# A change to a kernel

A Trainium2 kernel in raw Bass. Each change is traced through the code before it is run; then its result is given, and at the end why.

## The inputs

From the reference program:

~~~python
kernel_name = 'mk_flamingo_gated_d1_seqx_r2_73ea10'
~~~

The reference program's inputs, by name, type and shape:

~~~text
x: float32 [4, 1024, 512]
ctx_2048: float32 [4, 1024, 1024]
mask_BxS2_fk1: float32 [4, 1024]
g_xattn: float32 [1]
g_ffn: float32 [1]
L0_xattn_W_src: float32 [1024, 1024]
L0_xattn_b_src: float32 [1024]
L0_xattn_W_tgt: float32 [512, 512]
L0_xattn_b_tgt: float32 [512]
L0_xattn_W_out: float32 [512, 1024]
L0_xattn_b_out: float32 [512]
L0_ffn_w1: float32 [2048, 512]
L0_ffn_conv_w: float32 [2048, 1, 3]
L0_ffn_conv_b: float32 [2048]
L0_ffn_w2: float32 [512, 2048]
~~~

## The kernel

This version passes the check below. Parts that the changes do not touch are left out, as marked.

~~~python
from contextlib import ExitStack
import concourse.bass as bass
from concourse import mybir
F32 = mybir.dt.float32
F32R = mybir.dt.float32r
BF16 = mybir.dt.bfloat16
ALU = mybir.AluOpType
ACT = mybir.ActivationFunctionType
AX = mybir.AxisListType
P = 128
B, S, D, SRC = 4, 1024, 512, 1024
H, HD = 8, 64
HID = 2048
NT = S // P
KD, KS, KH = D // P, SRC // P, HID // P
CH = 512
NCH = B * S // CH
CT = CH // P
PAIRS = H // 2
MAGIC = 12582912.0
MASKED = -(2.0 ** 120)
LN_EPS = 1e-5
ds = bass.ds
NP = 6
def flamingo_gated_block(nc, x, ctxT, mask, mask_cols, g_x, g_f, wsT, bk_cols, b_v, wtT, bq_cols, woT, b_out,
                         w1T, conv_w, conv_b, w2T, ident_d, sum_d, ones_d, out):
    kd = nc.dram_tensor("k_split", (B * PAIRS, 2, P, S), F32).ap()
    qd = nc.dram_tensor("q_split", (B * PAIRS, 2, P, S), F32).ap()
    vd = nc.dram_tensor("v_full", (B * S, D), F32).ap()
    md = nc.dram_tensor("row_max", (B * PAIRS, 16, 2, P), F32).ap()
    base_d = nc.dram_tensor("base", (B * S, D), F32).ap()
    x2_d = nc.dram_tensor("x2", (B * S, D), F32).ap()
    xi_d = nc.dram_tensor("x_int", (B * S, D), BF16).ap()
    w1q_d = nc.dram_tensor("w1_ternary", (D, HID), BF16).ap()
    w2q_d = nc.dram_tensor("w2_ternary", (HID, D), BF16).ap()
    with ExitStack() as ctx:
        used = {"at": 16512}
        def sb(name, shape, dt):
            size = 2 if dt == BF16 else 4
            for n in shape[1:]:
                size *= n
            t = nc.alloc_sbuf_tensor_at(name, shape, dt, offset=used["at"])
            used["at"] += (size + 31) // 32 * 32
            return t
        def sem(name):
            return ctx.enter_context(nc.semaphore(name))
        ps = ctx.enter_context(nc.psum_tensor("ps", [P, 8, 512], F32))
        ident = sb("ident", [P, P], F32)
# ... lines 49 to 60 left out
        convw = sb("convw", [P, KH, 3], F32)
        convb = sb("convb", [P, KH], F32)
# ... lines 63 to 66 left out
        PERSIST = used["at"]
        wsh = sb("wsh", [P, KS, 2 * D], F32R)
        wsl = sb("wsl", [P, KS, 2 * D], F32R)
        WSTAGE = used["at"]
# ... lines 71 to 76 left out
        TOP_AB = used["at"]
# ... lines 78 to 89 left out
        TOP_A = used["at"]
        CRAW = (229344 - 4 * KS * CH) // 32 * 32
# ... lines 92 to 96 left out
        CHL = used["at"]
        chl = sb("chl", [P, 2, KS, CH], F32R)
        CHUNK_END = used["at"]
# ... lines 100 to 107 left out
        w1q = sb("w1q", [P, KD, HID], BF16)
        w2q = sb("w2q", [P, KH, D], BF16)
        TOP_W = used["at"]
        SLOT = 4 * KS * CH
        VV = CHL + 4 * KD * CH
# ... lines 113 to 134 left out
        XN = used["at"]
# ... lines 136 to 162 left out
        D_SMALL = XN + 4 * NT * D + 8 * S
        used["at"] = TOP_W
        hT = sb("hT", [P, NT, HID], F32)
        xi = sb("xi", [P, NT, D], BF16)
        DIAG = used["at"]
        diag = sb("diag", [P, NT, P], F32)
        assert used["at"] <= TOP_AB + SLOT
        used["at"] = DIAG - 2 * NT * D
        h_third = sb("h_third", [P, S], F32)
        last_tap = [sb("last_tap0", [P, S], F32), sb("last_tap1", [P, S], F32)]
        used["at"] = TOP_AB + SLOT
        gp = sb("gp", [P, 3, S + 2], F32)
        assert used["at"] <= CHL
        used["at"] = CHL
        xiT = sb("xiT", [P, KD, S], BF16)
        used["at"] = VV
        h_first = sb("h_first", [P, 2, S], F32)
        h = [h_first[:, 0], h_first[:, 1], h_third[:]]
        used["at"] = CHL + SLOT
        x2 = sb("x2t", [P, NT, D], F32)
        used["at"] = XN
# ... lines 184 to 194 left out
        row = sb("row", [P, S], F32)
# ... lines 196 to 251 left out
        dve_free5 = sem("dve_free5")
# ... lines 253 to 260 left out
        pe_st = sem("pe_st")
        pe_pv = sem("pe_pv")
        pe_z = sem("pe_z")
        pe_y = sem("pe_y")
        sp_xn_in = sem("sp_xn_in")
        sp_x2_in = sem("sp_x2_in")
        sp_out = sem("sp_out")
        sp_tick = sem("sp_tick")
        dve_tick = sem("dve_tick")
        dve_ln = sem("dve_ln")
        act_ln = sem("act_ln")
        dve_d = sem("dve_d")
        act_d = sem("act_d")
        pe_xt = sem("pe_xt")
        pe_row = sem("pe_row")
        pe_h = sem("pe_h")
        pool_tap = sem("pool_tap")
        pe_ct = sem("pe_ct")
        pe_ht = sem("pe_ht")
        pe_o = sem("pe_o")
        block = ctx.enter_context(nc.Block())
        AF_DVE = {name: i + 1 for i, name in enumerate([f"stat{j}" for j in range(CT)] + [f"aggr{j}" for j in range(CT)] + ["rstd"]
                                                       + [f"ln{j}" for j in range(CT)])}
        AF_DVE_N = len(AF_DVE)
        A_DVE = {}
# ... lines 286 to 291 left out
        A_DVE_N = n
        A_ACT = {name: i + 1 for i, name in enumerate([f"th{k}" for k in range(KD)] + [f"qh{m}" for m in range(PAIRS)])}
        A_ACT_N = len(A_ACT)
        B_DVE = {}
# ... lines 296 to 301 left out
        B_DVE_N = n
        B_ACT = {name: i + 1 for i, name in enumerate([f"kh{m}" for m in range(PAIRS)]
                                                      + [f"vh{j}" for j in range(CT)])}
        B_ACT_N = len(B_ACT)
        NG, UNITS, LEAD = B * PAIRS, 16 * B * PAIRS, 22
        LAST = 2 * NG - 1
        ZBLK = {4 * blk + 6: blk for blk in range(LAST)} | {4 * LAST + 4: LAST}
        TURNS = {8 * g - 3: g for g in range(1, NG)}
        YS = {32 * (b + 1) + i: [(b, i)] for b in range(B - 1) for i in range(NT)}
        YS[131] = [(B - 1, i) for i in range(NT)]
        MACROS = 132
        DIRECT = UNITS - NT // 2
        use4, use5, inv = {}, {}, {}
# ... lines 315 to 332 left out
                use5["y", b, i] = len(use5)
        def first_bank(n):
            return 4 if n >= LEAD else 4 + 2 * (n % 2) if n < K_PART else 2 * (n % 2)
        def turn_bank(g):
            return 4 if g else 0
        K_PART = 10
        K_UNITS = {(m, part): 3 * m + part - 2 for m in range(PAIRS) for part in range(3) if m or part == 2}
        V_UNITS = {(0, 3): 10, (0, 6): 11, (0, 8): 12, (1, 3): 13, (1, 6): 14, (1, 8): 15,
                   (2, 5): 16, (2, 7): 17, (2, 8): 18, (3, 3): 19, (3, 6): 20, (3, 8): 21}
        def y_bank(b, i):
            return 4 if b == B - 1 and i % 2 else 5
        def heads(n):
            of_both = (0, dve_free4, use4["a", n]), (1, dve_free5, use5["b", n])
            return of_both[::-1] if (n - LEAD) // 2 in YS else of_both
        def added(u):
            return 7 * (u // NT) + max(1, u % NT)
        def counts(names):
            return {name: i + 1 for i, name in enumerate(names)}, len(names)
        LC_DVE, LC_DVE_N = counts([f"stat{i}" for i in range(NT)] + [f"aggr{i}" for i in range(NT)] + ["rstd", "neg", "nmr"]
                                  + [f"am{i}" for i in range(NT)] + ["amc", "rec", "asc", "adq"])
        LC_ACT, LC_ACT_N = counts(["std"] + [f"n{i}" for i in range(NT)]
                                  + [f"{w}{i - (w == 'c')}" for i in range(NT + 1) for w in ("r", "c")
                                     if not (w == "r" and i == NT) and not (w == "c" and i == 0)])
        LN_DVE, LN_DVE_N = counts([f"stat{i}" for i in range(NT)] + [f"aggr{i}" for i in range(NT)] + ["rstd"]
# ... lines 357 to 359 left out
        LN_ACT, LN_ACT_N = counts(["row"] + [f"xT{i}" for i in range(NT // 2)])
        D_DVE, D_DVE_N = counts(["g0", "g1"]
# ... lines 362 to 366 left out
        D_ACT, D_ACT_N = counts(["c1_0", "c2_0", "c1_1", "c2_1"]
# ... lines 368 to 385 left out
        N_SPLIT = len(splits)
        N_FAST = 4
        POOL_B, POOL_ALL = 2 * KS, 2 * (N_SPLIT - N_FAST)
        def stage(i, like):
            t = wstage[:, i % 2, :]
            return t.rearrange("p (k o) -> p k o", k=2) if len(like.shape) == 3 else t
        @block.sync
        def _(sp):
            def load_x(c, slot):
                sp.dma_start(xa[:, slot], x[ds(c * CH, CH), :].rearrange("(j p) d -> p j d", p=P)).then_inc(sp_xa[slot], 16)
            def load_split(i):
                if 2 <= i < N_FAST + 2:
                    sp.wait_ge(dve_wl, i - 1)
                elif i >= 2:
                    sp.wait_ge(pool_split, 2 * (i - 1 - N_FAST))
                sp.dma_start(stage(i, splits[i][0]), splits[i][0]).then_inc(sp_wstage[i % 2], 16)
# ... lines 402 to 418 left out
            def a_stores(b, half):
                c = b * 2 + half
                for m in range(PAIRS):
                    sl = m % 2
                    sp.wait_ge(act_a, c * A_ACT_N + A_ACT[f"qh{m}"])
                    sp.wait_ge(dve_a, c * A_DVE_N + A_DVE[f"ql{m}"])
                    for w, t in ((0, kqh), (1, kql)):
                        sp.dma_start(qd[b * PAIRS + m, w, :, half * CH:(half + 1) * CH], t[:, sl, :].bitcast(F32)).then_inc(sp_q_out[sl], 16)
                sp.wait_ge(dve_a, c * A_DVE_N + A_DVE[f"base{CT - 1}"])
            def a_loads(b, half):
                c = b * 2 + half
                if half == 0:
                    sp.dma_start(maskb[:], mask[ds(b, 1), 0:CH].broadcast_to([P, CH])).then_inc(sp_maska, 16)
                else:
                    sp.dma_start(maskb[:], mask[ds(b, 1), CH:S].broadcast_to([P, CH])).then_inc(sp_maska, 16)
                for i, src in enumerate((w1_flat, w2_flat)):
                    sp.dma_start(wraw[:, i, :], src[ds(c * P, P), :]).then_inc(sp_wraw, 16)
# ... lines 436 to 450 left out
            def load_craw(b, half):
                sp.dma_start(craw[:], ctxT[ds(b, 1), :, half * CH:(half + 1) * CH].rearrange("a (k p) s -> p (a k) s", p=P)).then_inc(sp_craw, 16)
            def load_maskb(b, half):
                sp.dma_start(maskb[:], mask[ds(b, 1), half * CH:(half + 1) * CH].broadcast_to([P, CH])).then_inc(sp_maskk, 16)
            def load_wraw(c):
                for i, src in enumerate((w1_flat, w2_flat)):
                    sp.dma_start(wraw[:, i, :], src[ds(c * P, P), :]).then_inc(sp_wraw2, 16)
            def load_qk(g):
                sp.dma_start(qh[g % 3][:].bitcast(F32), qd[g, 0]).then_inc(sp_qk[g % 3], 16)
                sp.dma_start(kh[g % 3][:].bitcast(F32), kd[g, 0]).then_inc(sp_qk[g % 3], 16)
            def load_lo(g):
                sp.dma_start(ql[g % 2][:].bitcast(F32), qd[g, 1]).then_inc(sp_lo[g % 2], 16)
                sp.dma_start(kl[g % 2][:].bitcast(F32), kd[g, 1]).then_inc(sp_lo[g % 2], 16)
            def load_vv(g):
                b, m = g // PAIRS, g % PAIRS
                sp.dma_start(vv[g % 2][:], vd[b * S:(b + 1) * S, m * P:(m + 1) * P].rearrange("(j p) d -> p j d", p=P)).then_inc(sp_vv[g % 2], 16)
            def load_mrow(b):
                sp.dma_start(mbias[:, b % 2, :], mask[b:b + 1, :].broadcast_to([P, S])).then_inc(sp_mrow[b % 2], 16)
            def max_out(g):
                sp.wait_ge(dve_free4, use4["t", g] + 1)
                sp.dma_start(md[g], (mt if g else mt0)[:].bitcast(F32)).then_inc(sp_max_out, 16)
            def max_rows(g):
                sp.wait_ge(sp_max_out, 16 * (g + 1))
                if g < 2:
                    sp.wait_ge(pool_zero, 5)
                for e in range(2):
                    sp.dma_start(maug[g % 2][64 * e:64 * e + 2, :].bitcast(F32).rearrange("w (i t) -> w i t", t=P),
                                 md[g, 8 * e:8 * e + 8].rearrange("i w t -> w i t")).then_inc(sp_maug[g % 2], 16)
# ... lines 479 to 547 left out
            def store_x2(b):
                sp.wait_ge(dve_free5, use5["y", b, NT - 1] + 1)
                sp.dma_start(x2_d[b * S:(b + 1) * S, :].rearrange("(j p) d -> p j d", p=P), bx[:]).then_inc(sp_x2_out, 16)
            def load_xi(b):
                sp.wait_ge(sp_xi_out, 16 * (b + 1))
                sp.dma_start(xi[:], xi_d[b * S:(b + 1) * S, :].rearrange("(j p) d -> p j d", p=P)).then_inc(sp_xi_in, 16)
            def load_xn(b):
                sp.dma_start(xn[:], x2_d[ds(b * S, S), :].rearrange("(j p) d -> p j d", p=P)).then_inc(sp_xn_in, 16)
# ... lines 556 to 592 left out
            def load_x2(b):
                sp.dma_start(x2[:], x2_d[b * S:(b + 1) * S, :].rearrange("(j p) d -> p j d", p=P)).then_inc(sp_x2_in, 16)
            load_x2(0)
            load_xn(B - 1)
            for b in range(B):
                if b + 1 < B - 1:
                    sp.wait_ge(pe_ct, (b + 1) * KH)
                    sp.wait_ge(pool_tap, (b + 1) * KH)
                    load_xi(b + 1)
                sp.wait_ge(dve_d, (b + 1) * D_DVE_N)
                sp.dma_start(out[b * S:(b + 1) * S, :].rearrange("(j p) d -> p j d", p=P), x2[:]).then_inc(sp_out, 16)
                sp.wait_ge(sp_out, 16 * (b + 1))
# ... lines 605 to 607 left out
        def _(pool):
            for i in range(N_FAST, N_SPLIT):
                _, hi, lo = splits[i]
                pool.wait_ge(sp_wstage[i % 2], 16 * (i // 2 + 1))
                nc.gpsimd.tensor_copy(hi, stage(i, hi)).then_inc(pool_split, 1)
                pool.wait_ge(pool_split, 2 * (i - N_FAST) + 1)
                nc.gpsimd.tensor_tensor(lo, stage(i, hi), hi.bitcast(F32), ALU.subtract).then_inc(pool_split, 1)
            pool.wait_ge(dve_cl, NCH * KS)
            nc.gpsimd.memset(nmt[:], 0.0).then_inc(pool_zero, 1)
            nc.gpsimd.memset(aug1[:].bitcast(F32), 0.0).then_inc(pool_zero, 1)
            pool.wait_ge(pe_bv, (NCH - 1) * CT + 8)
            for i in range(2):
                nc.gpsimd.memset(maug[i][:].bitcast(F32), 0.0).then_inc(pool_zero, 1)
            pool.wait_ge(pool_zero, 4)
            nc.gpsimd.memset(aug1[0:2, :].bitcast(F32), 1.0)
            nc.gpsimd.memset(aug1[64:66, :].bitcast(F32), 1.0).then_inc(pool_zero, 1)
            for blk in range(2 * NG):
                for j in range(1, NT if blk < LAST else NT // 2):
                    pool.wait_ge(act_p, 8 * blk + j + 1)
                    if j == 1:
                        if blk >= 2:
                            pool.wait_ge(pe_z, blk - 1)
                        first = pr[:, 8 * blk % NP, :]
                    else:
                        pool.wait_ge(pool_acc, 7 * blk + j - 1)
                        first = acc[:, blk % 2, :]
                    nc.gpsimd.tensor_tensor(acc[:, blk % 2, :], first, pr[:, (8 * blk + j) % NP, :], ALU.add).then_inc(pool_acc, 1)
            with pool.Fori(0, B) as b:
                for j in range(KH):
                    pool.wait_ge(act_d, b * D_ACT_N + D_ACT[f"c2_{j}"])
                    nc.gpsimd.tensor_tensor(h[j % 3], h[j % 3], last_tap[j % 2][:], ALU.add).then_inc(pool_tap, 1)
        def act_ln_std(act, b):
            act.wait_ge(dve_ln, LN_DVE[f"aggr{NT - 1}"])
            act.activation(rs2[:, 0, :], mv2[:, :, 1], ACT.Sqrt, bias=eps).then_inc(act_std2, 1)
        def act_ln_row(act, b):
            act.wait_ge(pe_row, b + 1)
            act.activation(row[:], ps[:, 2:4, :].rearrange("p a t -> p (a t)"), ACT.Copy).then_inc(act_ln, 1)
        def act_ln_turned(act, b, u):
            act.wait_ge(pe_xt, b * (NT // 2) + u + 1)
            act.activation(xiT[:, :, u * 2 * P:(u + 1) * 2 * P].rearrange("p k (j t) -> p j k t", j=2),
                           ps[:, 2 + u % 2, :].bitcast(BF16).rearrange("p (j k t) -> p j k t", k=KD, j=2), ACT.Copy).then_inc(act_ln, 1)
        def c_act(act):
            def exp(u):
                blk, j = u // NT, u % NT
                act.wait_ge(pe_st, u + 1)
                if u >= NP:
                    act.wait_ge(pe_pv, u - NP + 1)
                    act.wait_ge(pool_acc, added(u - NP))
                act.activation(pr[:, u % NP, :], ps[:, 2 * (u % 2):2 * (u % 2) + 2, :].rearrange("p a t -> p (a t)"), ACT.Exp,
                               bias=mcol[:, (u // 64) * NT + j:(u // 64) * NT + j + 1], scale=1.0 / HD ** 0.5).then_inc(act_p, 1)
            def upper(blk):
                b, m, t = blk // 8, blk % 8 // 2, blk % 2
                act.wait_ge(dve_un, blk + 1)
                if b:
                    act.wait_ge(pe_y, 8 * (b - 1) + 4 * t + 4)
                act.activation(uh[:, m, t * CH:(t + 1) * CH], un[:, blk % 2, :], ACT.Copy).then_inc(act_uh, 1)
            act.wait_ge(dve_mbias, 2)
            act.wait_ge(dve_b, NCH * B_DVE_N)
            act.wait_ge(act_b, NCH * B_ACT_N)
            def layer_norm(b, k):
                an, dn = b * LC_ACT_N, b * LC_DVE_N
                if k == 10:
                    act.wait_ge(dve_lc, dn + LC_DVE[f"aggr{NT - 1}"])
                    act.activation(rs2[:, 0, :], mv2[:, :, 1], ACT.Sqrt, bias=eps).then_inc(act_lc, 1)
                if 12 <= k < 12 + NT:
                    i = k - 12
                    act.wait_ge(dve_lc, dn + LC_DVE["nmr"])
                    act.activation(lnx[:, i, :], bx[:, i, :], ACT.Identity, bias=nmr[:, i:i + 1],
                                   scale=rs2[:, 1, i:i + 1]).then_inc(act_lc, 1)
                if 22 <= k < 22 + NT:
                    i = k - 22
                    act.wait_ge(dve_lc, dn + LC_DVE["asc"])
                    act.activation(lnx[:, i, :], lnx[:, i, :], ACT.Identity, bias=magic, scale=asc[:, i:i + 1]).then_inc(act_lc, 1)
                if 23 <= k < 23 + NT:
                    i = k - 23
                    act.wait_ge(act_lc, an + LC_ACT[f"r{i}"])
                    if i == 0 and b:
                        act.wait_ge(sp_xi_out, 16 * b)
                    act.activation(xic[:, i, :], lnx[:, i, :], ACT.Copy, bias=-MAGIC).then_inc(act_lc, 1)
# ... lines 687 to 703 left out
        def _(act):
            def std(c):
                act.wait_ge(dve_af, c * AF_DVE_N + AF_DVE[f"aggr{CT - 1}"])
                act.activation(rstd[:, 0, :], mv[:, :, 1], ACT.Sqrt, bias=eps).then_inc(act_std, 1)
# ... lines 708 to 724 left out
            def weight_hi(i):
                act.wait_ge(sp_wstage[i % 2], 16 * (i // 2 + 1))
                act.activation(splits[i][1], stage(i, splits[i][1]), ACT.Copy).then_inc(act_wh, 1)
# ... lines 728 to 739 left out
            def split_hi(c, slot):
                act.wait_ge(sp_craw, c * 16 + 16)
                act.wait_ge(pe_bv, c * CT + 4)
                for k in range(KS):
                    act.activation(chh[:, slot, k, :], craw[:, k, :], ACT.Copy).then_inc(act_ch, 1)
            def b_chunk(b, half, last):
                c = b * 2 + half
                if not last:
                    split_hi(c + 1, 1 - half)
                for m in range(PAIRS):
                    act.wait_ge(dve_b, c * B_DVE_N + B_DVE[f"k{m}"])
                    act.wait_ge(sp_k_out[m % 2], c * 64 + 32 * (m // 2) + 32)
                    act.activation(kqh[:, m % 2, :], kq[:, m % 2, :], ACT.Copy).then_inc(act_b, 1)
                for j in range(CT):
                    act.wait_ge(dve_b, c * B_DVE_N + B_DVE[f"v{j}"])
                    act.wait_ge(sp_v_out[j % 2], c * 32 + 16 * (j // 2) + 16)
                    act.activation(vst[:, j % 2, :], vf[:], ACT.Copy, scale=maskc[:, ds(c * CT + j, 1)]).then_inc(act_b, 1)
            act.wait_ge(pe_aq, NCH * PAIRS)
            split_hi(0, 0)
# ... lines 759 to 767 left out
            for half in range(2):
                b_chunk(B - 1, half, half == 1)
            c_act(act)
            def ffn(b, nxt):
                dn, an = b * D_DVE_N, b * D_ACT_N
                def taps(j):
                    act.wait_ge(dve_d, dn + D_DVE[f"g{j}"])
                    if j >= 3:
                        act.wait_ge(pe_ct, b * KH + j - 2)
                    act.activation(h[j % 3], gp[:, j % 3, 1:S + 1], ACT.Identity, bias=convb[:, j:j + 1],
                                   scale=convw[:, j, 1:2]).then_inc(act_d, 1)
                    if j >= 2:
                        act.wait_ge(pool_tap, b * KH + j - 1)
                    act.activation(last_tap[j % 2][:], gp[:, j % 3, 2:S + 2], ACT.Copy, scale=convw[:, j, 2:3]).then_inc(act_d, 1)
                def integers(i):
                    if i == 0:
                        for part, cols in (("a", slice(0, HID // 2)), ("", slice(HID // 2, HID))):
                            act.wait_ge(dve_d, dn + D_DVE["sc0" + part])
                            act.activation(hi8[:, 0, cols], hT[:, 0, cols], ACT.Copy, bias=-MAGIC).then_inc(act_d, 1)
                        return
                    act.wait_ge(dve_d, dn + D_DVE[f"sc{i}"])
                    if i >= 2:
                        act.wait_ge(pe_ht, b * (NT + 1) + i)
                    act.activation(hi8[:, i % 2, :], hT[:, i, :], ACT.Copy, bias=-MAGIC).then_inc(act_d, 1)
                taps(0)
                taps(1)
                for j in range(KH):
                    if j + 2 < KH:
                        taps(j + 2)
                    act.wait_ge(pe_ct, b * KH + j + 1)
                    act.activation(hT[:, :, j * P:(j + 1) * P], ps[:, 4 + 2 * (j % 2):6 + 2 * (j % 2), :].rearrange("p a (i t) -> p (a i) t", t=P),
                                   ACT.Silu).then_inc(act_d, 1)
                integers(0)
                for i in range(NT):
                    if i == 0:
                        for t in range(2):
                            if t:
                                integers(1)
                            act.wait_ge(pe_ht, b * (NT + 1) + t + 1)
                            act.activation(hq[:, 0, 8 * t:8 * t + 8].rearrange("p j t -> p (j t)"), ps[:, 4 + t, :].bitcast(BF16),
                                           ACT.Copy).then_inc(act_d, 1)
                        continue
                    if i + 1 < NT:
# ... lines 811 to 814 left out
                    act.activation(hq[:, i % 2].rearrange("p j t -> p (j t)"),
                                   ps[:, 4 + 2 * (i % 2):6 + 2 * (i % 2), :].rearrange("p a t -> p (a t)").bitcast(BF16), ACT.Copy).then_inc(act_d, 1)
                    if b == B - 2 and i == 1:
                        act_ln_std(act, b + 1)
# ... lines 819 to 825 left out
        def ln_stat(dve, b, i):
            if i == 0:
                dve.wait_ge(sp_xn_in, 16)
            dve.bn_stats(st2[:, i, :], xn[:, i, :]).then_inc(dve_ln, 1)
        def dve_diagonal(dve, b):
            dve.tensor_tensor(diag[:], ident[:].unsqueeze(1).broadcast_to([P, NT, P]),
                              adq[:, b, :].unsqueeze(2).broadcast_to([P, NT, P]), ALU.mult).then_inc(dve_diag, 1)
        def ln_steps(dve, b):
            def done(name):
                dve.wait_ge(dve_ln, LN_DVE[name])
            def stats(i0):
                for i in range(i0, i0 + 4):
                    ln_stat(dve, b, i)
            def aggregate():
                for i in range(NT):
                    done(f"stat{i}")
                    dve.sem_inc(dve_tick, 1)
                    dve.bn_aggr(mv2[:, i, :], st2[:, i, :]).then_inc(dve_ln, 1)
            def normal():
                dve.wait_ge(act_std2, 1)
                dve.reciprocal(rs2[:, 1, :], rs2[:, 0, :]).then_inc(dve_ln, 1)
                done("rstd")
                for i in range(NT):
                    dve.tensor_scalar(xn[:, i, :], xn[:, i, :], mv2[:, i, 0:1], rs2[:, 1, i:i + 1], ALU.subtract, ALU.mult).then_inc(dve_ln, 1)
            def maxes(i0):
                for i in range(i0, i0 + 4):
                    done(f"ln{i}")
                    dve.tensor_reduce(amax[:, i:i + 1], xn[:, i, :], AX.X, ALU.max, apply_absolute_value=True).then_inc(dve_ln, 1)
            def scales():
                done(f"am{NT - 1}")
                dve.tensor_scalar(amax[:], amax[:], 1e-5, None, ALU.max).then_inc(dve_ln, 1)
                done("amc")
                dve.reciprocal(asc[:], amax[:]).then_inc(dve_ln, 1)
                done("rec")
                dve.tensor_scalar(asc[:], asc[:], 127.0, None, ALU.mult).then_inc(dve_ln, 1)
                dve.tensor_scalar(adq[:, b, :], amax[:], deq1, None, ALU.mult).then_inc(dve_ln, 1)
                done("adq")
                dve_diagonal(dve, b)
            def integers(i0):
                for i in range(i0, i0 + 4):
                    dve.tensor_scalar(xn[:, i, :], xn[:, i, :], asc[:, i:i + 1], MAGIC, ALU.mult, ALU.add).then_inc(dve_ln, 1)
                    done(f"xr{i}")
                    dve.tensor_scalar(xi[:, i, :], xn[:, i, :], MAGIC, None, ALU.subtract).then_inc(dve_ln, 1)
# ... lines 869 to 888 left out
        def dve_bias(dve, b):
            dve.wait_ge(sp_mrow[b % 2], 16 * (b // 2 + 1))
            dve.tensor_scalar(mbias[:, b % 2, :], mbias[:, b % 2, :], 0.0, MASKED, ALU.is_equal, ALU.mult).then_inc(dve_mbias, 1)
            dve.wait_ge(dve_mbias, b + 1 + (b > 0))
        def dve_rows(dve, g):
            dve.wait_ge(pe_mt, g + 1)
            if g:
                dve.wait_ge(sp_max_out, 16 * g)
            parts = mt if g else mt0
            dve.tensor_copy(parts[:, 0, :], ps[0:16, turn_bank(g), 0:P]).then_inc(dve_inv, 1)
            dve.wait_ge(dve_inv, inv["row", g])
            dve.tensor_tensor(parts[:, 1, :], ps[0:16, turn_bank(g), 0:P], parts[:, 0, :].bitcast(F32), ALU.subtract).then_inc(dve_free4, 1)
        def c_dve(dve):
            def sums(blk):
                dve.wait_ge(pe_z, blk + 1)
                dve.transpose(zt[:], ps[:, 4, :]).then_inc(dve_free4, 1)
            def inverse(blk):
                dve.wait_ge(dve_free4, use4["z", blk] + 1)
                dve.reciprocal(zr[:], zt[:].rearrange("p (a r) -> p a r", r=32)[:, :, 0]).then_inc(dve_inv, 1)
                dve.wait_ge(dve_inv, inv["r", blk])
                dve.transpose(rb[:].rearrange("p (a r) -> p a r", r=32), zr[:].unsqueeze(2).broadcast_to([P, 16, 32])).then_inc(dve_inv, 1)
            def normal(blk):
                dve.wait_ge(dve_inv, inv["t", blk])
                dve.wait_ge(pe_pv, 8 * blk + 8)
                if blk >= 2:
                    dve.wait_ge(dve_ul, blk - 1)
                dve.tensor_tensor(un[:, blk % 2, :], ps[:, 6 + blk % 2, :], rb[:], ALU.mult).then_inc(dve_un, 1)
            def lower(blk):
                m, t = blk % 8 // 2, blk % 2
                dve.wait_ge(act_uh, blk + 1)
                dve.tensor_tensor(ul[:, m, t * CH:(t + 1) * CH], un[:, blk % 2, :], uh[:, m, t * CH:(t + 1) * CH].bitcast(F32),
                                  ALU.subtract).then_inc(dve_ul, 1)
            def finish(b, i):
                if i == 0:
                    dve.wait_ge(sp_bx, 16 * (b + 1))
                dve.wait_ge(pe_y, b * NT + i + 1)
                dve.scalar_tensor_tensor(out=bx[:, i, :], in0=ps[:, y_bank(b, i), :], scalar=gate_x, in1=bx[:, i, :],
                                         op0=ALU.mult, op1=ALU.add).then_inc(dve_free5, 1)
            def layer_norm(b, k):
                dn = b * LC_DVE_N
                def done(name):
                    dve.wait_ge(dve_lc, dn + LC_DVE[name])
                if 1 <= k < 1 + NT:
                    dve.wait_ge(dve_free5, use5["y", b, k - 1] + 1)
                    dve.bn_stats(st2[:, k - 1, :], bx[:, k - 1, :]).then_inc(dve_lc, 1)
                if k == 9:
                    done(f"stat{NT - 1}")
                    for i in range(NT):
                        dve.bn_aggr(mv2[:, i, :], st2[:, i, :]).then_inc(dve_lc, 1)
                if k == 11:
                    dve.wait_ge(act_lc, b * LC_ACT_N + LC_ACT["std"])
                    dve.reciprocal(rs2[:, 1, :], rs2[:, 0, :]).then_inc(dve_lc, 1)
                    dve.tensor_scalar(nmr[:], mv2[:, :, 0], -1.0, None, ALU.mult).then_inc(dve_lc, 1)
                    done("neg")
                    dve.tensor_tensor(nmr[:], nmr[:], rs2[:, 1, :], ALU.mult).then_inc(dve_lc, 1)
                if 13 <= k < 13 + NT:
                    i = k - 13
                    dve.wait_ge(act_lc, b * LC_ACT_N + LC_ACT[f"n{i}"])
                    dve.tensor_reduce(amax[:, i:i + 1], lnx[:, i, :], AX.X, ALU.max, apply_absolute_value=True).then_inc(dve_lc, 1)
                if k == 21:
                    done(f"am{NT - 1}")
                    dve.tensor_scalar(amax[:], amax[:], 1e-5, None, ALU.max).then_inc(dve_lc, 1)
                    done("amc")
                    dve.reciprocal(asc[:], amax[:]).then_inc(dve_lc, 1)
                    done("rec")
                    dve.tensor_scalar(asc[:], asc[:], 127.0, None, ALU.mult).then_inc(dve_lc, 1)
                    dve.tensor_scalar(adq[:, b, :], amax[:], deq1, None, ALU.mult).then_inc(dve_lc, 1)
            for s in range(MACROS - 1):
                for a in range(2):
# ... lines 958 to 971 left out
                if s == 123:
                    dve.wait_ge(pe_pv, 16 * (NG - 1))
                    dve_diagonal(dve, 0)
                for b, i in YS.get(s, ()):
                    finish(b, i)
                if s >= 32 and s < 128:
                    layer_norm(s // 32 - 1, s % 32)
            for i in range(NT // 2):
                finish(B - 1, i)
            for i in range(3):
                dve.memset(gp[:, i, 0:1], 0.0)
                dve.memset(gp[:, i, S + 1:S + 2], 0.0)
            dve.wait_ge(act_ln, LN_ACT["row"])
            for j in range(2):
                dve_scaled(dve, 0, j)
            for i in range(NT // 2, NT):
                finish(B - 1, i)
        def dve_scaled(dve, b, j):
            dve.wait_ge(pe_h, b * KH + j + 1)
            if j >= 3:
                dve.wait_ge(dve_d, b * D_DVE_N + D_DVE[f"c0{j - 3}"])
            dve.tensor_tensor(gp[:, j % 3, 1:S + 1], ps[:, 2 * (j % 2):2 * (j % 2) + 2, :].rearrange("p a t -> p (a t)"),
                              row[:], ALU.mult).then_inc(dve_d, 1)
        @block.vector
        def _(dve):
            dve.memset(magic, MAGIC)
            dve.memset(eps, LN_EPS).then_inc(dve_const, 1)
            def norm(b, slot):
                c = b * 2 + slot
                fn = c * AF_DVE_N
                dve.wait_ge(sp_xa[slot], b * 16 + 16)
                for j in range(CT):
# ... lines 1004 to 1013 left out
                for j in range(CT):
                    dve.tensor_scalar(lna[:, j, :], xa[:, slot, j, :], mv[:, j, 0:1], rstd[:, 1, j:j + 1],
                                      ALU.subtract, ALU.mult).then_inc(dve_af, 1)
            def weight_lo(i):
                dve.wait_ge(act_wh, i + 1)
                dve.tensor_tensor(splits[i][2], stage(i, splits[i][1]), splits[i][1].bitcast(F32), ALU.subtract).then_inc(dve_wl, 1)
            def a_chunk(b, slot, first, last):
                c = b * 2 + slot
                dn, an = c * A_DVE_N, c * A_ACT_N
                for k in range(KD):
                    dve.wait_ge(act_a, an + A_ACT[f"th{k}"])
                    dve.tensor_tensor(ltl[:, k, :], ps[:, k, :], lth[:, k, :].bitcast(F32), ALU.subtract).then_inc(dve_a, 1)
                if first:
# ... lines 1027 to 1029 left out
                    dve.wait_ge(sp_const, 128)
                    dve.tensor_scalar(bo[:], bo[:], gate_x, None, ALU.mult).then_inc(dve_const, 1)
                    dve.wait_ge(dve_const, 2)
                for j in range(CT):
                    dve.tensor_tensor(xa[:, slot, j, :], xa[:, slot, j, :], bo[:], ALU.add).then_inc(dve_a, 1)
                if not last:
                    norm(b + slot, 1 - slot)
# ... lines 1037 to 1069 left out
            def split_lo(c, slot):
                for k in range(KS):
                    dve.wait_ge(act_ch, c * KS + k + 1)
                    dve.tensor_tensor(chl[:, slot, k, :], craw[:, k, :], chh[:, slot, k, :].bitcast(F32), ALU.subtract).then_inc(dve_cl, 1)
# ... lines 1074 to 1095 left out
            def ternary(c, i):
                if i == 0:
                    dve.wait_ge(sp_wraw2, c * 32 + 32)
                    dve.wait_ge(sp_wq_out, c * 32 + 16)
                dve.tensor_scalar(wraw[:, i, :], wraw[:, i, :], wscale[:, i:i + 1], MAGIC, ALU.mult, ALU.add).then_inc(dve_b, 1)
                dve.wait_ge(dve_b, c * B_DVE_N + B_DVE[f"wr{i}"])
                dve.tensor_scalar(wraw[:, i, :], wraw[:, i, :], MAGIC + 1.0, MAGIC - 1.0, ALU.min, ALU.max).then_inc(dve_b, 1)
                dve.wait_ge(dve_b, c * B_DVE_N + B_DVE[f"wc{i}"])
                dve.tensor_scalar(wtb[:, i, :], wraw[:, i, :], MAGIC, None, ALU.subtract).then_inc(dve_b, 1)
            dve.wait_ge(dve_a, NCH * A_DVE_N)
            split_lo(0, 0)
            N = 1.0 / (D * HID)
# ... lines 1108 to 1120 left out
            def last_chunk():
# ... lines 1122 to 1127 left out
                for m in range(PAIRS):
# ... lines 1129 to 1136 left out
                    dve_tops(dve, K_UNITS[m, 2])
                    dve.wait_ge(act_b, an + B_ACT[f"kh{m}"])
                    dve.wait_ge(dve_b, dn + B_DVE[f"k{m}"])
                    dve.tensor_tensor(kql[:, m % 2, :], kq[:, m % 2, :], kqh[:, m % 2, :].bitcast(F32), ALU.subtract).then_inc(dve_b, 1)
                for j in range(CT):
# ... lines 1142 to 1147 left out
                    if j:
                        dve.wait_ge(act_b, an + B_ACT[f"vh{j - 1}"])
                    dve.tensor_tensor(vf[:], ps[:, 4 + j, :], bv[:], ALU.add).then_inc(dve_b, 1)
                    dve_tops(dve, V_UNITS[j, KS])
                    if j % 2 == 0:
# ... lines 1153 to 1155 left out
            def ffn(b, nxt):
                dn, an = b * D_DVE_N, b * D_ACT_N
                def done(name):
                    dve.wait_ge(dve_d, dn + D_DVE[name])
                def biggest(j):
                    dve.wait_ge(act_d, an + D_ACT[f"silu{j}"])
                    dve.tensor_reduce(hmax[:, j, :], hT[:, :, j * P:(j + 1) * P], AX.X, ALU.max, apply_absolute_value=True).then_inc(dve_d, 1)
                def round_up(i):
                    if i == 0:
                        for cols in (slice(0, HID // 2), slice(HID // 2, HID)):
                            dve.tensor_scalar(hT[:, 0, cols], hT[:, 0, cols], hsc[:, 0:1], MAGIC, ALU.mult, ALU.add).then_inc(dve_d, 1)
                        return
                    dve.tensor_scalar(hT[:, i, :], hT[:, i, :], hsc[:, i:i + 1], MAGIC, ALU.mult, ALU.add).then_inc(dve_d, 1)
                if b:
                    dve.wait_ge(act_ln, b * LN_ACT_N + LN_ACT["row"])
                    for j in range(2):
                        dve_scaled(dve, b, j)
                for j in range(KH):
                    if j + 2 < KH:
                        dve_scaled(dve, b, j + 2)
                    dve.wait_ge(pool_tap, b * KH + j + 1)
                    dve.scalar_tensor_tensor(out=h[j % 3], in0=gp[:, j % 3, 0:S], scalar=convw[:, j, 0:1], in1=h[j % 3],
                                             op0=ALU.mult, op1=ALU.add).then_inc(dve_d, 1)
                    if j >= 2:
                        biggest(j - 2)
                biggest(KH - 2)
                biggest(KH - 1)
                done(f"hmax{KH - 1}")
                dve.tensor_reduce(hm[:], hmax[:].rearrange("p j i -> p i j"), AX.X, ALU.max).then_inc(dve_d, 1)
                done("hm")
                dve.tensor_scalar(hm[:], hm[:], 1e-5, None, ALU.max).then_inc(dve_d, 1)
                done("hmc")
                dve.reciprocal(hsc[:], hm[:]).then_inc(dve_d, 1)
                done("hrec")
                dve.tensor_scalar(hsc[:], hsc[:], 127.0, None, ALU.mult).then_inc(dve_d, 1)
                dve.tensor_scalar(hdq[:], hm[:], deq2, None, ALU.mult).then_inc(dve_d, 1)
                done("hdq")
                for i in range(3):
# ... lines 1194 to 1200 left out
                for i in range(NT):
# ... lines 1202 to 1206 left out
                    dve.scalar_tensor_tensor(out=x2[:, i, :], in0=ps[:, i % 2, :], scalar=hdq[:, i:i + 1], in1=x2[:, i, :],
                                             op0=ALU.mult, op1=ALU.add).then_inc(dve_d, 1)
            for b in range(B):
                ffn(b, b + 1 < B)
        def split_mm(pe, acc, lhs, rhs, n, between=None):
            for k in range(n):
                if between:
                    between(k)
                (lh, ll), (rh, rl) = lhs(k), rhs(k)
                pe.matmul(acc, lh, rh, start=k == 0, stop=False)
                pe.matmul(acc, lh, rl, start=False, stop=False)
                last = pe.matmul(acc, ll, rh, start=False, stop=k == n - 1)
            return last
        def ln_row(pe, b):
            pe.wait_ge(dve_diag, b + 1)
            for t in range(2):
                last = pe.matmul(ps[:, 2 + t, :], ones[:], diag[:, 4 * t:4 * t + 4, :], start=True, stop=True)
            last.then_inc(pe_row, 1)
# ... lines 1225 to 1255 left out
        def pe_rows(pe, g):
            pe.wait_ge(dve_nm, g + 1)
            pe.wait_ge(dve_free4, use4["t", g])
            pe.transpose(ps[:, turn_bank(g), 0:P], nmt[:], ident[:]).then_inc(pe_mt, 1)
# ... lines 1260 to 1293 left out
            def sums(blk):
                pe.wait_ge(pool_acc, 7 * blk + (7 if blk < LAST else 3))
                pe.wait_ge(dve_free4, use4["z", blk])
                for e in range(2):
                    last = pe.matmul(ps[64 * e:64 * e + 64, 4, :], ones[:, 0:HD], acc[:, blk % 2, e * CH:(e + 1) * CH],
                                     start=blk < LAST, stop=True)
                last.then_inc(pe_z, 1)
            def project(b, i):
                pe.wait_ge(dve_ul, 8 * b + 7 + i // 4)
                if b < B - 1 or i == 0:
                    pe.wait_ge(dve_free5, use5["y", b, i])
                elif i == 1:
                    pe.wait_ge(dve_free4, use4["z", LAST] + 1)
                else:
                    pe.wait_ge(dve_free5, use5["y", b, i - 2] + 1)
                split_mm(pe, ps[:, y_bank(b, i), :], lambda k: (uh[:, k, i * P:(i + 1) * P], ul[:, k, i * P:(i + 1) * P]),
                         lambda k: (wo2h[:, k, :], wo2l[:, k, :]), KD).then_inc(pe_y, 1)
# ... lines 1311 to 1338 left out
            project(B - 1, 1)
            pe.wait_ge(sp_w1, 16)
            pe.wait_ge(act_ln, LN_ACT_N)
            pe_first(pe, 0, 0)
            project(B - 1, 2)
            pe_first(pe, 0, 1)
            for i in range(3, NT):
                project(B - 1, i)
        def pe_first(pe, b, j):
            if j >= 2:
                pe.wait_ge(dve_d, b * D_DVE_N + D_DVE[f"g{j - 2}"])
            for t in range(2):
                for k in range(KD):
                    last = pe.matmul(ps[:, 2 * (j % 2) + t, :], w1q[:, k, j * P:(j + 1) * P], xiT[:, k, t * 512:(t + 1) * 512],
                                     start=k == 0, stop=k == KD - 1)
            last.then_inc(pe_h, 1)
        @block.tensor
        def _(pe):
            def turn(c):
                pe.wait_ge(dve_af, c * AF_DVE_N + AF_DVE_N)
                for k in range(KD):
                    for j in range(CT):
                        last = pe.transpose(ps[:, k, j * P:(j + 1) * P], lna[:, j, k * P:(k + 1) * P], ident[:])
                    last.then_inc(pe_at, 1)
# ... lines 1363 to 1399 left out
                    def rhs(k):
                        if first and m == 0:
                            pe.wait_ge(dve_cl, k + 1)
                        return chh[:, half, k, :], chl[:, half, k, :]
# ... lines 1404 to 1420 left out
            def last_chunk():
# ... lines 1422 to 1425 left out
                    def between(k):
                        if m and k in (3, 6):
                            pe_tops(pe, K_UNITS[m, k // 3 - 1])
# ... lines 1429 to 1431 left out
                for j in range(CT):
                    pe.wait_ge(dve_free4, use4["a", K_PART - 2 + j // 2] + 1)
                    pe.wait_ge(dve_free5, use5["b", K_PART - 2 + j // 2] + 1)
                    def between(k):
                        if j == 2 and k == 3:
                            pe_rows(pe, 0)
                        if (j, k) in V_UNITS:
                            pe_tops(pe, V_UNITS[j, k])
# ... lines 1440 to 1444 left out
            def ffn(b, nxt):
                dn, an = b * D_DVE_N, b * D_ACT_N
                def turn_h(i):
                    if i == 0:
                        pe.wait_ge(act_d, an + D_ACT["sub0a"])
                    else:
                        pe.wait_ge(act_d, an + D_ACT[f"sub{i}"])
                    if i >= 2:
                        pe.wait_ge(act_d, an + D_ACT[f"hT{i - 2}"])
                    for j in range(KH):
                        if i == 0 and j == KH // 2:
                            last.then_inc(pe_ht, 1)
                            pe.wait_ge(act_d, an + D_ACT["sub0"])
                        last = pe.transpose(ps[:, 4 + 2 * (i % 2) + j // 8, :].bitcast(BF16)[:, (j % 8) * P:(j % 8 + 1) * P],
                                            hi8[:, i % 2, j * P:(j + 1) * P], identb[:])
                    last.then_inc(pe_ht, 1)
                pe.wait_ge(act_ln, b * LN_ACT_N + LN_ACT_N)
                for j in range(3):
                    if b or j == 2:
                        pe_first(pe, b, j)
                if b == 0:
                    pe.wait_ge(dve_free5, use5["y", B - 1, NT - 1] + 1)
                for j in range(KH):
                    if j + 3 < KH:
                        pe_first(pe, b, j + 3)
                    pe.wait_ge(dve_d, dn + D_DVE[f"c0{j}"])
                    if j >= 2:
                        pe.wait_ge(act_d, an + D_ACT[f"silu{j - 2}"])
                    for i in range(NT):
                        last = pe.transpose(ps[:, 4 + 2 * (j % 2) + i // 4, (i % 4) * P:(i % 4 + 1) * P], h[j % 3][:, i * P:(i + 1) * P], ident[:])
                    last.then_inc(pe_ct, 1)
                turn_h(0)
                if b == 0:
                    pe.wait_ge(sp_w2, 16)
                for i in range(NT):
                    if i + 1 < NT and i:
                        turn_h(i + 1)
                    pe.wait_ge(act_d, an + D_ACT[f"hT{i}" if i else "hTa0"])
                    if i >= 2:
                        pe.wait_ge(dve_d, dn + D_DVE[f"o{i - 2}"])
                    for j in range(KH):
                        if i == 0 and j == KH // 2:
                            turn_h(1)
                            pe.wait_ge(act_d, an + D_ACT["hT0"])
                        last = pe.matmul(ps[:, i % 2, :], hq[:, i % 2, j, :], w2q[:, j, :], start=j == 0, stop=j == KH - 1)
                    last.then_inc(pe_o, 1)
                    if nxt and i == NT - 3:
                        ln_row(pe, b + 1)
                    if nxt and i >= NT - 2:
                        for u in range(2):
                            ln_turn(pe, b + 1, 2 * (i - (NT - 2)) + u)
                pe.wait_ge(dve_d, dn + D_DVE[f"o{NT - 1}"])
            for b in range(B):
                ffn(b, b + 1 < B)
_INS = ["x", "ctxT", "mask", "mask_cols", "g_x", "g_f", "wsT", "bk_cols", "b_v", "wtT", "bq_cols", "woT", "b_out",
        "w1T", "conv_w", "conv_b", "w2T", "ident", "sumid", "ones"]
def kernel(**inputs):
# ... lines 1502 to 1506 left out
    def cols(v):
        return v.reshape(-1, P).T
# ... lines 1509 to 1532 left out
    for name in _INS:
        v = np.ascontiguousarray(arrays[name])
        feed[f"in_{name}"] = v
        args.append(nc.dram_tensor(f"in_{name}", v.shape, mybir.dt.from_np(v.dtype), kind="ExternalInput").ap())
    out = nc.dram_tensor("out_0", (B * S, D), F32, kind="ExternalOutput").ap()
# ... lines 1538 to 1541 left out
~~~

## The check

Each version is built for the chip and then run in the instruction-level simulator with its race detector on. The run must end, and the outputs must be finite and agree with the reference within bounds. A version can fail by a data race, a semaphore race, a deadlock, NaN or inf, wrong values, a read of memory that it has not written, or a refusal by the build. The simulator fills memory that was never written with NaN and refuses most reads of bytes that still belong to an earlier tile. The race detector takes semaphore waits and drains, with what follows from them, as order. Queue order serves between TensorE's matmuls and transposes, except in the row-tile case below; on another engine it does not order a compute instruction's write after an earlier compute instruction's read, whatever the distance. It also counts as data races, when nothing orders them, two engines on one PSUM bank and 32-partition quadrant, reads included; two matmuls from different row tiles of one tiling mode into one bank and quadrant; and two Pool instructions in which different Q7 cores both read or both write the same 16 partitions, the cores being counted from each operand's start partition. A wait on an engine's compute instruction covers its earlier compute instructions. Most reads of SBUF or PSUM bytes last written under another tensor's name are refused, padding included.

## Change 1, to the kernel above

~~~diff
--- before.py
+++ after.py
@@ -171,7 +171,6 @@
         h_third = sb("h_third", [P, S], F32)
         last_tap = [sb("last_tap0", [P, S], F32), sb("last_tap1", [P, S], F32)]
         used["at"] = TOP_AB + SLOT
-        gp = sb("gp", [P, 3, S + 2], F32)
         assert used["at"] <= CHL
         used["at"] = CHL
         xiT = sb("xiT", [P, KD, S], BF16)
@@ -267,6 +266,7 @@
         sp_out = sem("sp_out")
         sp_tick = sem("sp_tick")
         dve_tick = sem("dve_tick")
+        pool_tick = sem("pool_tick")
         dve_ln = sem("dve_ln")
         act_ln = sem("act_ln")
         dve_d = sem("dve_d")
@@ -339,6 +339,8 @@
         K_UNITS = {(m, part): 3 * m + part - 2 for m in range(PAIRS) for part in range(3) if m or part == 2}
         V_UNITS = {(0, 3): 10, (0, 6): 11, (0, 8): 12, (1, 3): 13, (1, 6): 14, (1, 8): 15,
                    (2, 5): 16, (2, 7): 17, (2, 8): 18, (3, 3): 19, (3, 6): 20, (3, 8): 21}
+        def pair(j):
+            return ps[:, 2 * (j % 3):2 * (j % 3) + 2, :].rearrange("p a t -> p (a t)")
         def y_bank(b, i):
             return 4 if b == B - 1 and i % 2 else 5
         def heads(n):
@@ -635,7 +637,9 @@
             with pool.Fori(0, B) as b:
                 for j in range(KH):
                     pool.wait_ge(act_d, b * D_ACT_N + D_ACT[f"c2_{j}"])
-                    nc.gpsimd.tensor_tensor(h[j % 3], h[j % 3], last_tap[j % 2][:], ALU.add).then_inc(pool_tap, 1)
+                    pool.sem_inc(pool_tick, 1)
+                    pool.wait_ge(dve_d, b * D_DVE_N + D_DVE[f"c0{j}"])
+                    nc.gpsimd.tensor_tensor(h[j % 3][:, 0:S - 1], h[j % 3][:, 0:S - 1], last_tap[j % 2][:, 0:S - 1], ALU.add).then_inc(pool_tap, 1)
         def act_ln_std(act, b):
             act.wait_ge(dve_ln, LN_DVE[f"aggr{NT - 1}"])
             act.activation(rs2[:, 0, :], mv2[:, :, 1], ACT.Sqrt, bias=eps).then_inc(act_std2, 1)
@@ -774,11 +778,11 @@
                     act.wait_ge(dve_d, dn + D_DVE[f"g{j}"])
                     if j >= 3:
                         act.wait_ge(pe_ct, b * KH + j - 2)
-                    act.activation(h[j % 3], gp[:, j % 3, 1:S + 1], ACT.Identity, bias=convb[:, j:j + 1],
+                    act.activation(h[j % 3], pair(j), ACT.Identity, bias=convb[:, j:j + 1],
                                    scale=convw[:, j, 1:2]).then_inc(act_d, 1)
                     if j >= 2:
                         act.wait_ge(pool_tap, b * KH + j - 1)
-                    act.activation(last_tap[j % 2][:], gp[:, j % 3, 2:S + 2], ACT.Copy, scale=convw[:, j, 2:3]).then_inc(act_d, 1)
+                    act.activation(last_tap[j % 2][:, 0:S - 1], pair(j)[:, 1:S], ACT.Copy, scale=convw[:, j, 2:3]).then_inc(act_d, 1)
                 def integers(i):
                     if i == 0:
                         for part, cols in (("a", slice(0, HID // 2)), ("", slice(HID // 2, HID))):
@@ -795,7 +799,7 @@
                     if j + 2 < KH:
                         taps(j + 2)
                     act.wait_ge(pe_ct, b * KH + j + 1)
-                    act.activation(hT[:, :, j * P:(j + 1) * P], ps[:, 4 + 2 * (j % 2):6 + 2 * (j % 2), :].rearrange("p a (i t) -> p (a i) t", t=P),
+                    act.activation(hT[:, :, j * P:(j + 1) * P], ps[:, 6:8, :].rearrange("p a (i t) -> p (a i) t", t=P),
                                    ACT.Silu).then_inc(act_d, 1)
                 integers(0)
                 for i in range(NT):
@@ -978,9 +982,6 @@
                     layer_norm(s // 32 - 1, s % 32)
             for i in range(NT // 2):
                 finish(B - 1, i)
-            for i in range(3):
-                dve.memset(gp[:, i, 0:1], 0.0)
-                dve.memset(gp[:, i, S + 1:S + 2], 0.0)
             dve.wait_ge(act_ln, LN_ACT["row"])
             for j in range(2):
                 dve_scaled(dve, 0, j)
@@ -988,10 +989,7 @@
                 finish(B - 1, i)
         def dve_scaled(dve, b, j):
             dve.wait_ge(pe_h, b * KH + j + 1)
-            if j >= 3:
-                dve.wait_ge(dve_d, b * D_DVE_N + D_DVE[f"c0{j - 3}"])
-            dve.tensor_tensor(gp[:, j % 3, 1:S + 1], ps[:, 2 * (j % 2):2 * (j % 2) + 2, :].rearrange("p a t -> p (a t)"),
-                              row[:], ALU.mult).then_inc(dve_d, 1)
+            dve.tensor_tensor(pair(j), pair(j), row[:], ALU.mult).then_inc(dve_d, 1)
         @block.vector
         def _(dve):
             dve.memset(magic, MAGIC)
@@ -1173,8 +1171,9 @@
                 for j in range(KH):
                     if j + 2 < KH:
                         dve_scaled(dve, b, j + 2)
-                    dve.wait_ge(pool_tap, b * KH + j + 1)
-                    dve.scalar_tensor_tensor(out=h[j % 3], in0=gp[:, j % 3, 0:S], scalar=convw[:, j, 0:1], in1=h[j % 3],
+                    done(f"g{j}")
+                    dve.wait_ge(act_d, an + D_ACT[f"c2_{j}"])
+                    dve.scalar_tensor_tensor(out=h[j % 3][:, 1:S], in0=pair(j)[:, 0:S - 1], scalar=convw[:, j, 0:1], in1=h[j % 3][:, 1:S],
                                              op0=ALU.mult, op1=ALU.add).then_inc(dve_d, 1)
                     if j >= 2:
                         biggest(j - 2)
@@ -1345,11 +1344,12 @@
             for i in range(3, NT):
                 project(B - 1, i)
         def pe_first(pe, b, j):
-            if j >= 2:
-                pe.wait_ge(dve_d, b * D_DVE_N + D_DVE[f"g{j - 2}"])
+            if j >= 3:
+                pe.wait_ge(dve_d, b * D_DVE_N + D_DVE[f"c0{j - 3}"])
+                pe.wait_ge(act_d, b * D_ACT_N + D_ACT[f"c2_{j - 3}"])
             for t in range(2):
                 for k in range(KD):
-                    last = pe.matmul(ps[:, 2 * (j % 2) + t, :], w1q[:, k, j * P:(j + 1) * P], xiT[:, k, t * 512:(t + 1) * 512],
+                    last = pe.matmul(ps[:, 2 * (j % 3) + t, :], w1q[:, k, j * P:(j + 1) * P], xiT[:, k, t * 512:(t + 1) * 512],
                                      start=k == 0, stop=k == KD - 1)
             last.then_inc(pe_h, 1)
         @block.tensor
@@ -1460,18 +1460,18 @@
                     last.then_inc(pe_ht, 1)
                 pe.wait_ge(act_ln, b * LN_ACT_N + LN_ACT_N)
                 for j in range(3):
+                    if b == 0 and j == 2:
+                        pe.wait_ge(dve_free5, use5["y", B - 1, NT - 1] + 1)
                     if b or j == 2:
                         pe_first(pe, b, j)
-                if b == 0:
-                    pe.wait_ge(dve_free5, use5["y", B - 1, NT - 1] + 1)
                 for j in range(KH):
-                    if j + 3 < KH:
-                        pe_first(pe, b, j + 3)
-                    pe.wait_ge(dve_d, dn + D_DVE[f"c0{j}"])
-                    if j >= 2:
-                        pe.wait_ge(act_d, an + D_ACT[f"silu{j - 2}"])
+                    if j >= 1 and j + 2 < KH:
+                        pe_first(pe, b, j + 2)
+                    pe.wait_ge(pool_tap, b * KH + j + 1)
+                    if j >= 1:
+                        pe.wait_ge(act_d, an + D_ACT[f"silu{j - 1}"])
                     for i in range(NT):
-                        last = pe.transpose(ps[:, 4 + 2 * (j % 2) + i // 4, (i % 4) * P:(i % 4 + 1) * P], h[j % 3][:, i * P:(i + 1) * P], ident[:])
+                        last = pe.transpose(ps[:, 6 + i // 4, (i % 4) * P:(i % 4 + 1) * P], h[j % 3][:, i * P:(i + 1) * P], ident[:])
                     last.then_inc(pe_ct, 1)
                 turn_h(0)
                 if b == 0:
~~~

### Trace

1. The hunks, in order.
- `gp` is no longer allocated in SBUF.
- New semaphore `pool_tick`.
- New `pair(j)`: PSUM banks `2*(j%3)` and `2*(j%3)+1`, so j=0 gives 0-1, j=1 gives 2-3, j=2 gives 4-5.
- Pool add: adds `sem_inc(pool_tick)` and a wait on `dve_d` at `c0{j}`; columns become `0:S-1`.
- ACT `taps`: both activations read `pair(j)` in PSUM.
- ACT Silu reads banks 6-7 for every j.
- The `gp` memsets in `c_dve` go; no wait goes with them.
- `dve_scaled` works in place on `pair(j)`; the wait on `c0{j-3}` goes.
- DVE tap: waits `g{j}` and `act_d` at `c2_{j}` instead of `pool_tap`; writes `h[:, 1:S]`, reads `pair(j)[:, 0:S-1]`.
- `pe_first`: banks by `j%3`; waits `c0{j-3}` and `c2_{j-3}` for j≥3 instead of `g{j-2}` for j≥2.
- PE `ffn`: the `dve_free5` wait moves ahead of `pe_first(0,2)`; lookahead j+2; transposes wait `pool_tap` and `silu{j-1}` and write banks 6-7.

2. Are the new operands legal? `dve.tensor_tensor(pair(j), pair(j), row[:], ALU.mult)` has one PSUM tensor input and an fp32 PSUM output. The Trainium skill, "PSUM — Partial Sum Buffer", allows VectorE one tensor input from PSUM and 4-byte writes into it. The `scalar_tensor_tensor` also has one PSUM input, and its scalar `convw` is in SBUF. Pool touches `h` and `last_tap`, both SBUF. `pair(j)[:, 1:S]` starts 4 bytes in, aligned to fp32. The printed lines no longer name `gp`. No refusal follows from these.

3. Arithmetic. Before, `gp` column t+1 held g[t] with zero pads: h[t] = w1·g[t]+b + w2·g[t+1] + w0·g[t-1]. After: `last_tap[t] = w2·pair[t+1]` for t=0..1022, added to `h[0:1023]`; `h[1:1024] += w0·pair[0:1023]`. The dropped terms at t=1023 and t=0 were the pads. `last_tap` column 1023 is neither written nor read. The values agree up to order of addition.

4. The chain on `pair(j)` within one batch. PE `pe_first` raises `pe_h`; DVE `g{j}` waits `b*KH+j+1`; ACT `taps(j)` waits `g{j}`; DVE `c0{j}` waits `c2_{j}`, which covers `c1_{j}`; `pe_first(j+3)` waits `c0{j}` and `c2_{j}`. For j=3, banks 0-1: PE waits `c00` and `c2_0`, and `g3` follows through `pe_h`≥4, so the removed `c0{j-3}` wait is implied. Each engine has the bank pair alone.

5. `h`, `last_tap` and banks 6-7. `h[j%3]`: ACT write, DVE after `c2_j`, Pool after `c2_j` and `c0j`, PE after `pool_tap`≥j+1, ACT rewrite at j+3 after `pe_ct`≥j+1. `last_tap` at j waits `pool_tap`≥j-1, the add of j-2. Transpose j waits `silu{j-1}`, and Silu j waits `pe_ct`≥j+1. `turn_h(1)` writes banks 6-7 after `sub1`, an ACT instruction later than `silu15`. For b=0, transpose 0 follows `project`, which waited `dve_ul`, itself behind `normal`'s read of banks 6-7. These are ordered.

6. Deadlock? PE order for b=0: first 0,1,2; T0; first 3; T1; first 4; T2; … first 15 at j=13; T14; T15. DVE: g0,g1,g2,c00,g3,c01,g4,c02,biggest0. ACT: taps0,taps1,taps2,silu0,taps3,silu1.
- T0 needs Pool 0, which needs `c00`; `c00` sits behind `g2`, which needs first 2, issued before T0.
- first 3 needs `c00`, `c2_0`: done. T1 needs Pool 1, `c01`, `g3`, first 3, `silu0`: all earlier.
- taps3 needs `g3` and `pe_ct`≥1, `pool_tap`≥2. At j=7: T7 needs `c07` behind `g9`, first 9 precedes T7 and needs `c06`, `c2_6`. `biggest(5)` needs `silu5`, behind taps7.
- The moved `dve_free5` wait needs the last `finish`, behind `g1`, which needs first 1, already issued.
No cycle appears. The DVE increments on `dve_d` keep their printed order, so the name tables still match. `pool_tick` has no waiter.

7. Banks 4-5 at b=0, j=2. `y_bank(3,i)` is 4 for odd i, 5 for even. The wait `use5["y", B-1, NT-1]+1` is the last `finish` on DVE and covers the earlier ones. Ordered.

8. Banks 4-5 at b=1, j=2: new users of banks that `turn_h` and the `hq` copy use for even i. The last such read is ACT `hT6` of b=0. PE waited `hT7` before matmul i=7, which covers it. `pe_first(1,2)` has no wait of its own now, but banks 4-5 were last written by PE and read by ACT, and PE's wait for `hT7` covers that read, so it is safe. Banks 0-1 at (1,0) follow `o{NT-1}`. T0 of b=1 into banks 6-7 follows `hT7`.

9. Banks 2-3 at b=1, j=1: `pe.wait_ge(act_ln, b * LN_ACT_N + LN_ACT_N)` covers the `row` and `xT` copies out of banks 2-3. Ordered.

10. Banks 2-3 at the end of a batch: `ln_row(pe, b+1)` at i=5 and `ln_turn` write them. The last j with j%3=1 is 13. Its last readers are `c2_13` and `c013`; T13 waited `pool_tap`≥14, behind both. Ordered.

11. Start of `h` use for b=1. `taps(0..2)` have no `pe_ct` wait, but `g0` of b=1 follows PE's first (1,0), later than T13–T15 of b=0, and a wait on an engine's compute instruction covers its earlier compute instructions. `last_tap[0]` at (1,0): Pool adds 14 and 15 were waited on by T14, T15. Ordered.

12. The sync queue. `h_third` and `last_tap` start at `DIAG - 2*NT*D`, over `xi` (8192 bytes: `h_third`, `last_tap0`) and `diag` (4096 bytes: `last_tap1`). `load_xi(b+1)` waits `pe_ct` and `pool_tap` at `(b+1)*KH`; both counts are unchanged. `last_tap0` now leaves column 1023 as `xi` bytes, and no access reads it under the tap's name. `load_xi` (for the last batch, DVE's `integers` in `ln_steps`) rewrites all of `xi`, and `dve_diagonal` all of `diag`, before they are read.

13. First writes over those aliases. Before, `taps(2)` of b=0 wrote `h_third` after `g2`; that holds still. `taps(0)` writes `last_tap0` over `xi` after `g0`, which follows PE's first (b,0), later than the `xi` transposes. `last_tap1` over `diag` follows `ln_row` likewise. Writes of `diag` for b+1 come later on DVE than `biggest(15)`, which waits `silu15`, behind T15 and Pool add 15.

14. Did the memsets carry order? They raised no semaphore and wrote only `gp`. Did `g{j-2}` in `pe_first` order anything else? It guarded the old two-slot banks only. DVE's old `pool_tap` wait put Pool's reads of j before later DVE work; step 13 shows that order survives through `silu15`.

15. Same-engine neighbours. `c0j` reads what `g{j}` wrote on DVE: `done(f"g{j}")` closes it. `g{j+3}` writes after `c0j` read, closed through PE in step 4. ACT `taps(2)` at b=0 reads banks 4-5 after `g2`, later than every `finish`. At b=0, `g0` now writes banks 0-1 and ACT reads them while `project` uses 4-5: different banks. The Pool waits use the register `b` on a third semaphore expression, with `sem_inc` between two waits; its operands all start at partition 0.

16. Left out: the `D_DVE`/`D_ACT` tables, the middle of `ffn` on ACT and DVE, `ln_turn`, the rest of `c_pe`. The names `c2_{j}`, `c0{j}`, `g{j}`, `silu{j}` are all used by the earlier code.

17. Weighing. No traced hazard is left open, no cycle was found, and the arithmetic is preserved. The riskiest new access is `pe_first(pe, 0, 2)` into banks 4-5 while `finish` reads them, closed by `pe.wait_ge(dve_free5, use5["y", B - 1, NT - 1] + 1)` placed before it. Next is the reuse of a pair after three trips, closed by the `c0{j-3}` and `c2_{j-3}` waits. The version is expected to pass.

Verdict before the run: it passes the check (chance of passing: 80 in 100).

### Result

The version passed the check. It also gave the right result on a Trainium2 chip.

## Why change 1 passed

A near version failed with a data race:

~~~text
PsumBankConflict: PSUM bank conflict (core 0): DVE READ(ps) and the earlier Activation READ(ps) both use PSUM bank 0, partitions 0-31, and nothing orders them: the earlier instruction is Activation instruction #576 and engine DVE is only synchronized with Activation instructions through #575.
Prior Instruction I-3592 : ACT Activation out=[dt.float32@last_tap0_136_set:[[1024, 128], [1, 1023]]] in=[dt.float32@ps_set+1:[[4096, 128], [1, 1023]], 0, dt.float32@convw_56_set+2:[[48, 128], [1, 1]], 0] func=ActivationFunctionType.Copy  update:S[act_d]++1
[cut]
~~~

From that version to this one:

~~~diff
--- before.py
+++ after.py
@@ -1173,5 +1173,5 @@
                         dve_scaled(dve, b, j + 2)
                     done(f"g{j}")
-                    dve.wait_ge(act_d, an + D_ACT[f"c1_{j}"])
+                    dve.wait_ge(act_d, an + D_ACT[f"c2_{j}"])
                     dve.scalar_tensor_tensor(out=h[j % 3][:, 1:S], in0=pair(j)[:, 0:S - 1], scalar=convw[:, j, 0:1], in1=h[j % 3][:, 1:S],
                                              op0=ALU.mult, op1=ALU.add).then_inc(dve_d, 1)
~~~

With `gp` gone, the scaled values stay in PSUM as `pair(j)`, and two engines read that bank pair: ACT in both activations of `taps(j)`, and DVE in the `scalar_tensor_tensor` with `in0=pair(j)[:, 0:S - 1]`. The deciding rule stands in the check: two engines on one PSUM bank and 32-partition quadrant, reads against reads included, are a data race when nothing orders them; by the Trainium skill, "PSUM — Partial Sum Buffer", two that are on it at once collide, raising an error, and colliding reads mostly return wrong data.

The line that keeps it right is `dve.wait_ge(act_d, an + D_ACT[f"c2_{j}"])`. It waits for ACT's second read, and by the check's rule covers the first.

The near version waited on `c1_{j}`. That orders the write of `h[j % 3]`, the true data dependency, but not the copy into `last_tap`. The message matches: the prior instruction I-3592 is a Copy from `ps` at offset 1, 1023 elements, into `last_tap0`, in bank 0; DVE is synchronized through #575, and the copy is #576. Bank 0 with `last_tap0` fits j=0, 6 or 12, likely j=0. The DVE read is not printed; it is likely the `c0{j}` tap.

In the kernel before the change the same reads went to `gp` in SBUF, where these two reads do not conflict, and `pool_tap` stood behind `c2_{j}`.

The trace in hindsight. The forecast was right; step 4 decided it: "DVE `c0{j}` waits `c2_{j}`, which covers `c1_{j}`". Step 17 ranked bank reuse as riskiest and did not name this read against read.

Step 15 is false in "a third semaphore expression": inside the `Fori`, `b` appears in two, `act_d` and `dve_d`.

Steps 6 and 16 rested on the left-out `D_DVE` and `D_ACT` tables, step 10 on `ln_turn`, step 13 on left-out DVE lines placing `dve_diagonal` after `biggest(15)`. The pass settles those doubts and the build of the Pool waits.

To carry over. When a staging buffer moves from SBUF into PSUM and two engines read it, check that the later reader waits for the other engine's last read of that bank, not only for the instruction that produces its data.
